# Second norm phase: sums and final scaling moved from the vector to the scalar engine; start-up waits relaxed in the attention and fold phases

A Trainium2 kernel in raw Bass, reviewed for correctness before it was run.

## The reference

~~~python
import numpy as np
import jax
import jax.numpy as jnp
def _softmax(x, axis=-1):
    return jax.nn.softmax(x, axis=axis)
def _gelu(x):
    return jax.nn.gelu(x, approximate=True)
def _silu(x):
    return jax.nn.silu(x)
def _sigmoid(x):
    return jax.nn.sigmoid(x)
def _layernorm(x, axis=-1, eps=1e-5):
    m = jnp.mean(x, axis=axis, keepdims=True)
    v = jnp.var(x, axis=axis, keepdims=True)
    return (x - m) / jnp.sqrt(v + eps)
def _scatter_add(tgt, idx, src, axis=0):
    return tgt.at[idx].add(src)
def _segment_sum(src, seg, n):
    return jax.ops.segment_sum(src, seg, n)
kernel_name = 'mk_conv_preact_d2_conv_nchw32_0c5461'
def setup_inputs(seed: int = 0):
    np.random.seed(seed)
    _w = jnp.asarray
    def _rec_inputs():
        import jax
        import jax.numpy as jnp
        _gk = jax.random.key(seed)
        x = -0.0005207 + 1.001 * jax.random.normal(jax.random.fold_in(_gk, 1), (16, 32, 64, 64), jnp.float32)
        return x
    x = _rec_inputs()
    def _L0_conv_setup():
        import jax, jax.numpy as jnp
        import numpy as np
        KH, KW = (3, 3)
        STRIDE = (1, 1)
        PAD = (1, 1)
        NUM_ITERATIONS = 3
        EPS = 1e-12
        def squash(s, axis=-1):
            n2 = jnp.sum(s * s, axis=axis, keepdims=True)
            return s * n2 / ((1.0 + n2) * jnp.sqrt(n2 + EPS))
        def extract_patches(x, kh, kw, stride, pad):
            N, C, H, W = x.shape
            xp = jnp.pad(x, ((0, 0), (0, 0), (pad[0], pad[0]), (pad[1], pad[1])))
            Ho = (H + 2 * pad[0] - kh) // stride[0] + 1
            Wo = (W + 2 * pad[1] - kw) // stride[1] + 1
            rows = []
            for i in range(kh):
                cols = []
                for j in range(kw):
                    cols.append(xp[:, :, i:i + stride[0] * Ho:stride[0], j:j + stride[1] * Wo:stride[1]])
                rows.append(jnp.stack(cols, axis=-1))
            return jnp.stack(rows, axis=-2)
        key = jax.random.key(seed)
        k1, k2 = jax.random.split(key)
        x = jax.random.normal(k1, (16, 32, 64, 64), dtype=jnp.float32)
        weight = jax.random.normal(k2, (4, 4, KH, KW, 8, 8), dtype=jnp.float32)
        return {'x': x, 'weight': weight}
    _L0_conv_all = _L0_conv_setup()
    _L0_conv_in = {k: v for k, v in _L0_conv_all.items() if k in ('weight', )}
    del _L0_conv_all
    def _L1_conv_setup():
        import jax, jax.numpy as jnp
        import numpy as np
        NUM_HEADS = 8
        N_CHUNKS = 4
        EPS = 1e-05
        def _ln2(x):
            m = x.mean(axis=(1, 2), keepdims=True)
            v = x.var(axis=(1, 2), keepdims=True)
            return (x - m) / jnp.sqrt(v + EPS)
        def _dmha(x, Wr, Wqkv, Wp, bp):
            B, N, _ = x.shape
            xr = x @ Wr.T
            C2 = xr.shape[-1]
            hd = C2 // NUM_HEADS
            qkv = (xr @ Wqkv.T).reshape(B, N, 3, NUM_HEADS, hd).transpose(2, 0, 3, 1, 4)
            n = N // N_CHUNKS
            q = qkv[0].reshape(B, NUM_HEADS, N_CHUNKS, n, hd)
            k = qkv[1].reshape(B, NUM_HEADS, N_CHUNKS, n, hd)
            v = qkv[2].reshape(B, NUM_HEADS, N_CHUNKS, n, hd)
            scale = hd ** (-0.5)
            attn = jnp.einsum('bhcnd,bhcmd->bhcnm', q, k) * scale
            attn = jax.nn.softmax(attn, axis=-1)
            o = jnp.einsum('bhcnm,bhcmd->bhcnd', attn, v)
            o = o.transpose(0, 2, 3, 1, 4).reshape(B, N, C2)
            return o @ Wp.T + bp
        def _mlp(x, W1, b1, W2, b2):
            h = jax.nn.relu(x @ W1.T + b1)
            return h @ W2.T + b2
        key = jax.random.key(seed)
        ks = jax.random.split(key, 8)
        B, C, H, W = (8, 32, 64, 64)
        dim = C * 9
        c2 = dim // 2
        hid = dim // 4
        s = 0.02
        return {'x': jax.random.normal(ks[0], (B, C, H, W), jnp.float32), 'Wr': jax.random.normal(ks[1], (c2, dim), jnp.float32) * s, 'Wqkv': jax.random.normal(ks[2], (3 * c2, c2), jnp.float32) * s, 'Wp': jax.random.normal(ks[3], (dim, c2), jnp.float32) * s, 'bp': jnp.zeros((dim,), jnp.float32), 'W1': jax.random.normal(ks[4], (hid, dim), jnp.float32) * s, 'b1': jnp.zeros((hid,), jnp.float32), 'W2': jax.random.normal(ks[5], (dim, hid), jnp.float32) * s, 'b2': jnp.zeros((dim,), jnp.float32)}
    _L1_conv_all = _L1_conv_setup()
    _L1_conv_in = {k: v for k, v in _L1_conv_all.items() if k in ('Wr', 'Wqkv', 'Wp', 'bp', 'W1', 'b1', 'W2', 'b2', )}
    del _L1_conv_all
    return {
        "x": x,
        "L0_conv_weight": _L0_conv_in["weight"],
        "L1_conv_Wr": _L1_conv_in["Wr"],
        "L1_conv_Wqkv": _L1_conv_in["Wqkv"],
        "L1_conv_Wp": _L1_conv_in["Wp"],
        "L1_conv_bp": _L1_conv_in["bp"],
        "L1_conv_W1": _L1_conv_in["W1"],
        "L1_conv_b1": _L1_conv_in["b1"],
        "L1_conv_W2": _L1_conv_in["W2"],
        "L1_conv_b2": _L1_conv_in["b2"],
    }
def reference(x, L0_conv_weight, L1_conv_Wr, L1_conv_Wqkv, L1_conv_Wp, L1_conv_bp, L1_conv_W1, L1_conv_b1, L1_conv_W2, L1_conv_b2):
    import jax
    import jax.numpy as jnp
    def _L0_conv_ref(x, weight):
        import jax, jax.numpy as jnp
        import numpy as np
        KH, KW = (3, 3)
        STRIDE = (1, 1)
        PAD = (1, 1)
        NUM_ITERATIONS = 3
        EPS = 1e-12
        def squash(s, axis=-1):
            n2 = jnp.sum(s * s, axis=axis, keepdims=True)
            return s * n2 / ((1.0 + n2) * jnp.sqrt(n2 + EPS))
        def extract_patches(x, kh, kw, stride, pad):
            N, C, H, W = x.shape
            xp = jnp.pad(x, ((0, 0), (0, 0), (pad[0], pad[0]), (pad[1], pad[1])))
            Ho = (H + 2 * pad[0] - kh) // stride[0] + 1
            Wo = (W + 2 * pad[1] - kw) // stride[1] + 1
            rows = []
            for i in range(kh):
                cols = []
                for j in range(kw):
                    cols.append(xp[:, :, i:i + stride[0] * Ho:stride[0], j:j + stride[1] * Wo:stride[1]])
                rows.append(jnp.stack(cols, axis=-1))
            return jnp.stack(rows, axis=-2)
        F_out, F_in, kh, kw, out_len, in_len = weight.shape
        N, C, H, W = x.shape
        patches = extract_patches(x, kh, kw, STRIDE, PAD)
        Ho, Wo = (patches.shape[2], patches.shape[3])
        patches = patches.reshape(N, F_in, in_len, Ho, Wo, kh, kw)
        priors = jnp.einsum('nfdhwij,ofijud->nhwofiju', patches, weight)
        priors = priors.reshape(N, Ho, Wo, F_out, F_in * kh * kw, out_len)
        logits = jnp.zeros_like(priors)
        out = None
        for r in range(NUM_ITERATIONS):
            probs = jax.nn.softmax(logits, axis=-3)
            out = jnp.sum(probs * priors, axis=-2, keepdims=True)
            if r != NUM_ITERATIONS - 1:
                out = squash(out)
                logits = logits + jnp.sum(priors * out, axis=-1, keepdims=True)
        out = squash(jnp.squeeze(out, axis=-2))
        out = out.reshape(N, Ho, Wo, F_out * out_len)
        return jnp.transpose(out, (0, 3, 1, 2))
    def _L1_conv_ref(x, Wr, Wqkv, Wp, bp, W1, b1, W2, b2):
        import jax, jax.numpy as jnp
        import numpy as np
        NUM_HEADS = 8
        N_CHUNKS = 4
        EPS = 1e-05
        def _ln2(x):
            m = x.mean(axis=(1, 2), keepdims=True)
            v = x.var(axis=(1, 2), keepdims=True)
            return (x - m) / jnp.sqrt(v + EPS)
        def _dmha(x, Wr, Wqkv, Wp, bp):
            B, N, _ = x.shape
            xr = x @ Wr.T
            C2 = xr.shape[-1]
            hd = C2 // NUM_HEADS
            qkv = (xr @ Wqkv.T).reshape(B, N, 3, NUM_HEADS, hd).transpose(2, 0, 3, 1, 4)
            n = N // N_CHUNKS
            q = qkv[0].reshape(B, NUM_HEADS, N_CHUNKS, n, hd)
            k = qkv[1].reshape(B, NUM_HEADS, N_CHUNKS, n, hd)
            v = qkv[2].reshape(B, NUM_HEADS, N_CHUNKS, n, hd)
            scale = hd ** (-0.5)
            attn = jnp.einsum('bhcnd,bhcmd->bhcnm', q, k) * scale
            attn = jax.nn.softmax(attn, axis=-1)
            o = jnp.einsum('bhcnm,bhcmd->bhcnd', attn, v)
            o = o.transpose(0, 2, 3, 1, 4).reshape(B, N, C2)
            return o @ Wp.T + bp
        def _mlp(x, W1, b1, W2, b2):
            h = jax.nn.relu(x @ W1.T + b1)
            return h @ W2.T + b2
        B, C, H, W = x.shape
        xp = jnp.pad(x, ((0, 0), (0, 0), (1, 1), (1, 1)))
        pat = jnp.stack([xp[:, :, i:i + H, j:j + W] for i in range(3) for j in range(3)], axis=2)
        t = pat.reshape(B, C * 9, H * W).transpose(0, 2, 1)
        t = t + _dmha(_ln2(t), Wr, Wqkv, Wp, bp)
        t = t + _mlp(_ln2(t), W1, b1, W2, b2)
        y = t.transpose(0, 2, 1).reshape(B, C, 9, H, W)
        out = jnp.zeros((B, C, H + 2, W + 2), x.dtype)
        idx = 0
        for i in range(3):
            for j in range(3):
                out = out.at[:, :, i:i + H, j:j + W].add(y[:, :, idx])
                idx += 1
        return out[:, :, 1:H + 1, 1:W + 1]
    def _gn(v, G=16, eps=1e-5):
        B_, C_, H_, W_ = v.shape
        g = v.reshape(B_, G, C_ // G, H_, W_)
        m = jnp.mean(g, axis=(2, 3, 4), keepdims=True)
        s = jnp.var(g, axis=(2, 3, 4), keepdims=True)
        return ((g - m) / jnp.sqrt(s + eps)).reshape(v.shape)
    def _ln_c(v, eps=1e-6):
        m = jnp.mean(v, axis=1, keepdims=True)
        s = jnp.var(v, axis=1, keepdims=True)
        return (v - m) / jnp.sqrt(s + eps)
    def _ln_t(v, eps=1e-5):
        m = jnp.mean(v, axis=-1, keepdims=True)
        s = jnp.var(v, axis=-1, keepdims=True)
        return (v - m) / jnp.sqrt(s + eps)
    def _to_tokens(v):
        B_, C_, H_, W_ = v.shape
        return v.reshape(B_, C_, H_ * W_).transpose(0, 2, 1)
    def _from_tokens(t, like):
        B_, C_, H_, W_ = like.shape
        return t.transpose(0, 2, 1).reshape(B_, C_, H_, W_)
    x = x + _L0_conv_ref(_gn(x), L0_conv_weight)
    x = x + _L1_conv_ref(_gn(x), L1_conv_Wr, L1_conv_Wqkv, L1_conv_Wp, L1_conv_bp, L1_conv_W1, L1_conv_b1, L1_conv_W2, L1_conv_b2)
    return x
_drawn_inputs = setup_inputs
def setup_inputs(seed=0):
    import zlib
    import numpy as np
    out = dict(_drawn_inputs(seed))
    spreads = {'L1_conv_bp': (0.0, 0.881), 'L1_conv_b1': (0.0, 0.8), 'L1_conv_b2': (0.0, 0.87)}
    factors = {'L1_conv_Wr': 8.0,
     'L1_conv_Wqkv': 8.0,
     'L1_conv_Wp': 8.0,
     'L1_conv_W1': 5.332,
     'L1_conv_W2': 4.152}
    for name, (base, spread) in spreads.items():
        noise = np.random.default_rng([zlib.crc32(name.encode()), seed]).standard_normal(out[name].shape)
        drawn = base * np.exp(spread * noise) if base else spread * noise
        out[name] = jnp.asarray(drawn.astype(out[name].dtype))
    for name, factor in factors.items():
        out[name] = (out[name] * factor).astype(out[name].dtype)
    return out
~~~

## The kernel before

This version passed the check below.

Parts that the change does not touch are left out, as marked.

~~~python
from contextlib import ExitStack
import concourse.bass as bass
import numpy as np
from concourse import mybir
F32 = mybir.dt.float32
BF16 = mybir.dt.bfloat16
ALU = mybir.AluOpType
ACT = mybir.ActivationFunctionType
EXP_LN = "natural_log_exp_and_others"
AX_X = mybir.AxisListType.X
C = 32
IMG = 64
PIX = IMG * IMG
PAD = IMG + 2
TAPS = 9
GN_EPS = 1e-5
LN_EPS = 1e-5
SQUASH_EPS = 1e-12
CAPS, CLEN = 4, 8
LANES = 4
CHUNK = 512
CROWS = CHUNK // IMG
BLK = CHUNK // 128
HALF_ROWS = LANES * CROWS + 2
HALF = HALF_ROWS * PAD
ORDER = [4, 5, 0, 1, 2, 3, 8, 6, 7]
POOLED = {4, 5}
BATCHES = [(0, 1, 2, 3), (8,), (4, 5, 6, 7)]
AHEAD = 5
RINGS = 4
HEADS, HD = 8, 18
# ... lines 32 to 39 left out
def norm_phase(nc, ctx, sems, name, src, add, consts, halves, ln_halves=None, total=None):
    rows = src.shape[0]
    tiles = rows // 128
    def sb(n, shape, dt=F32):
        return ctx.enter_context(nc.sbuf_tensor(f"{name}_{n}", shape, dt))
    def sem(n):
        sems.append(nc.alloc_semaphore(f"{name}_{n}"))
        return sems[-1]
    raw = sb("raw", [128, 2, PIX])
    more = sb("more", [128, 2, PIX]) if add is not None else None
    padded = sb("padded", [128, 2, PAD, PAD])
    pairs = sb("pairs", [128, 128])
    stats = sb("stats", [128, TAPS - 1, 6])
    mv = sb("mv", [128, 2])
    work = sb("work", [128, 12])
    mom = sb("mom", [128, 2])
    ps = ctx.enter_context(nc.psum_tensor(f"{name}_ps", [128, 512], F32))
    if ln_halves is not None:
        sample = sb("sample", [128, 128])
        count = sb("count", [128, PIX])
        weighted = sb("weighted", [128, PIX])
        ln_pad = sb("ln_pad", [128, 2, PAD * PAD])
    loaded = [sem("loaded0"), sem("loaded1")]
    fixed = sem("fixed")
    cleared = sem("cleared")
    chain = sem("chain")
    to_pe = sem("to_pe")
    avg = sem("avg")
    to_act = sem("to_act")
    acted = sem("acted")
    images = sem("images")
    stored = [sem("stored0"), sem("stored1")]
    kept = [sem("kept0"), sem("kept1")]
    mats = 2 if ln_halves is not None else 1
    n_load = 2 if add is not None else 1
    n_ln = ln_halves is not None
    block = ctx.enter_context(nc.Block())
    per_load = 16 * (1 + (4 if add is not None else 0))
    def store(sp, t):
        sp.wait_ge(images, t + 1)
        for s in range(4):
            for h in range(2):
# ... lines 82 to 92 left out
    def _(sp):
        sp.dma_start(pairs[:, :], consts["pairs"]).then_inc(fixed, 16)
        if n_ln:
            sp.dma_start(sample[:, :], consts["sample"]).then_inc(fixed, 16)
            sp.dma_start(count[:, :], consts["count"].to_broadcast([128, PIX])).then_inc(fixed, 16)
        for t in range(tiles):
            if t >= 2:
                sp.wait_ge(images, t - 1)
                if add is not None:
                    sp.wait_ge(kept[t % 2], 16 * (t // 2))
# ... lines 103 to 107 left out
                    sp.dma_start(to, v).then_inc(loaded[t % 2], 16)
            if t >= 1:
                store(sp, t - 1)
        store(sp, tiles - 1)
        for p in range(2):
            sp.wait_ge(stored[p], 16 * (16 if n_ln else 8) * ((tiles + 1 - p) // 2))
            if add is not None:
                sp.wait_ge(kept[p], 16 * ((tiles + 1 - p) // 2))
    n_avg = 3 if n_ln else 2
    n_to_act = 2 if n_ln else 1
    n_acted = 4 if n_ln else 2
    @block.tensor
    def _(pe):
        pe.wait_ge(fixed, 16 * (1 + 2 * n_ln))
        for t in range(tiles):
            pe.wait_ge(to_pe, n_avg * t + 1)
            pe.matmul(ps[:, 0:2], pairs[:, :], mv[:, :], start=True, stop=True).then_inc(avg, 1)
            pe.wait_ge(to_pe, n_avg * t + 2)
            pe.matmul(ps[:, 0:1], pairs[:, :], work[:, 1:2], start=True, stop=True).then_inc(avg, 1)
            if n_ln:
                pe.wait_ge(to_pe, n_avg * t + 3)
                pe.matmul(ps[:, 0:2], sample[:, :], mom[:, :], start=True, stop=True).then_inc(avg, 1)
    @block.scalar
    def _(act):
        nc.scalar.preload_act_table_set(EXP_LN)
        act.wait_ge(cleared, 2)
        for t in range(tiles):
            act.wait_ge(to_act, n_to_act * t + 1)
            nc.scalar.activation(work[:, 4:5], work[:, 3:4], ACT.Ln).then_inc(acted, 1)
            act.wait_ge(acted, n_acted * t + 1)
            nc.scalar.activation(work[:, 5:6], work[:, 4:5], ACT.Exp, scale=-0.5).then_inc(acted, 1)
            if n_ln:
                act.wait_ge(to_act, n_to_act * t + 2)
                nc.scalar.activation(work[:, 4:5], work[:, 3:4], ACT.Ln).then_inc(acted, 1)
                act.wait_ge(acted, n_acted * t + 3)
                nc.scalar.activation(work[:, 5:6], work[:, 4:5], ACT.Exp, scale=-0.5).then_inc(acted, 1)
    @block.vector
    def _(dve):
        done = [0]
        def link(ins):
            done[0] += 1
            ins.then_inc(chain, 1)
            dve.wait_ge(chain, done[0])
        def newton():
            link(nc.vector.tensor_tensor(work[:, 7:8], work[:, 5:6], work[:, 5:6], ALU.mult))
            link(nc.vector.tensor_tensor(work[:, 7:8], work[:, 7:8], work[:, 3:4], ALU.mult))
            link(nc.vector.tensor_scalar(work[:, 7:8], work[:, 7:8], -0.5, 1.5, ALU.mult, ALU.add))
            link(nc.vector.tensor_tensor(work[:, 6:7], work[:, 7:8], work[:, 5:6], ALU.mult))
        for p in range(2):
            nc.vector.memset(padded[:, p, :, :], 0.0).then_inc(cleared, 1)
        dve.wait_ge(cleared, 2)
        if n_ln:
            dve.wait_ge(fixed, 48)
        for t in range(tiles):
            p = t % 2
# ... lines 163 to 170 left out
            link(last)
            nc.vector.bn_aggr(mv[:, :], stats[:, :, :].rearrange("p a b -> p (a b)")).then_inc(to_pe, 1)
            dve.wait_ge(avg, n_avg * t + 1)
            link(nc.vector.tensor_copy(work[:, 9:11], ps[:, 0:2]))
            link(nc.vector.tensor_tensor(work[:, 0:1], mv[:, 0:1], work[:, 9:10], ALU.subtract))
            nc.vector.tensor_tensor(work[:, 1:2], work[:, 0:1], work[:, 0:1], ALU.mult).then_inc(to_pe, 1)
            dve.wait_ge(avg, n_avg * t + 2)
            link(nc.vector.tensor_tensor(work[:, 2:3], ps[:, 0:1], work[:, 10:11], ALU.add))
            nc.vector.tensor_scalar(work[:, 3:4], work[:, 2:3], GN_EPS, None, ALU.add).then_inc(to_act, 1)
            dve.wait_ge(acted, n_acted * t + 2)
            newton()
            if t >= 2:
                dve.wait_ge(stored[p], 16 * (16 if n_ln else 8) * (t // 2))
            last = nc.vector.tensor_scalar(
                padded[:, p, 1:IMG + 1, 1:IMG + 1], raw[:, p, :].rearrange("p (a b) -> p a b", b=IMG),
                work[:, 9:10], work[:, 6:7], ALU.subtract, ALU.mult)
            if not n_ln:
                last.then_inc(images, 1)
                continue
            link(last)
            inner = padded[:, p, 1:IMG + 1, 1:IMG + 1]
            w3 = weighted[:, :].rearrange("p (a b) -> p a b", b=IMG)
            c3 = count[:, :].rearrange("p (a b) -> p a b", b=IMG)
            link(nc.vector.tensor_tensor(w3, inner, c3, ALU.mult))
            link(nc.vector.tensor_reduce(mom[:, 0:1], weighted[:, :], AX_X, ALU.add))
            link(nc.vector.tensor_tensor(w3, w3, inner, ALU.mult))
            nc.vector.tensor_reduce(mom[:, 1:2], weighted[:, :], AX_X, ALU.add).then_inc(to_pe, 1)
            dve.wait_ge(avg, n_avg * t + 3)
            link(nc.vector.tensor_copy(work[:, 9:11], ps[:, 0:2]))
            link(nc.vector.tensor_tensor(work[:, 0:1], work[:, 9:10], work[:, 9:10], ALU.mult))
            link(nc.vector.tensor_tensor(work[:, 2:3], work[:, 10:11], work[:, 0:1], ALU.subtract))
            nc.vector.tensor_scalar(work[:, 3:4], work[:, 2:3], LN_EPS, None, ALU.add).then_inc(to_act, 1)
            dve.wait_ge(acted, n_acted * t + 4)
            newton()
            nc.vector.tensor_scalar(
                ln_pad[:, p, :], padded[:, p, :, :].rearrange("p a b -> p (a b)"),
                work[:, 9:10], work[:, 6:7], ALU.subtract, ALU.mult).then_inc(images, 1)
SLOTS = 4 * LANES
def lights(slot, parts, kinds=("squash", "softmax")):
    found = []
    for part in parts:
        for lane in range(LANES):
            starts = [("softmax", r, 8 * r + lane + 1) for r in (0, 1)]
            starts += [("squash", q, 8 * q - 4 + lane + 1) for q in (1, 2)]
            if lane == 0 or part == "C":
                starts.append(("squash", 0, lane - 3))
# ... lines 217 to 246 left out
def routing_phase(nc, ctx, sems, halves, routed, w_sum, w_vote, w_uniform, consts):
    passes = halves.shape[0]
    def sb(n, shape, dt=F32):
        return ctx.enter_context(nc.sbuf_tensor(f"r_{n}", shape, dt))
    def sem(n):
        sems.append(nc.alloc_semaphore(f"r_{n}"))
# ... lines 253 to 287 left out
    pg = [ctx.enter_context(nc.psum_tensor(f"r_pg{i}", [128, CHUNK], F32)) for i in range(RINGS)]
    pl = ctx.enter_context(nc.psum_tensor("r_pl", [128, CHUNK], F32))
    pl9 = ctx.enter_context(nc.psum_tensor("r_pl9", [128, CHUNK], F32))
    ps = ctx.enter_context(nc.psum_tensor("r_ps", [128, CHUNK], F32))
    pt = ctx.enter_context(nc.psum_tensor("r_pt", [128, CHUNK], F32))
# ... lines 293 to 364 left out
    def tap_ap(h, lane, tap):
        i, j = divmod(tap, 3)
        return win[:, h, lane * CROWS + i:lane * CROWS + i + CROWS, j:j + IMG]
    def lanes_of(r, lane):
        return slice(0, LANES) if r == 0 else slice(lane, lane + 1)
    def pixels(tile, r, lane):
        return tile[:, lanes_of(r, lane), :].rearrange("p l (b c) -> p (l b) c", c=C)
    def piece(r, lane, k):
        return parts[:, lanes_of(r, lane), :, k, :].rearrange("p l b c -> p (l b) c")
    def by_capsule(ap):
        return ap.rearrange("p (k o f) -> p k f o", o=CAPS, f=CAPS)
    def over_capsules(ap, k):
        return ap.rearrange("p (k f) -> p k f", f=CAPS).unsqueeze(2).to_broadcast([128, k, CAPS, CAPS])
    block = ctx.enter_context(nc.Block())
    @block.sync
    def _(sp):
        for to, src in ((ws[:, :, :], w_sum), (wu[:, :, :], w_uniform), (ident[:, :], consts["ident"]), (pick[:, :, :], consts["pick"])):
            sp.dma_start(to, src).then_inc(fixed, 16)
        for k in range(4):
            sp.dma_start(wv_f[C * k:C * k + C, :], w_vote).then_inc(fixed, 16)
        with sp.Fori(0, passes // 2) as i:
            for h in range(2):
# ... lines 387 to 397 left out
    def _(pool):
        pool.sem_inc(pooled.sem, pooled.base)
        def slot(p, s, heavy, which):
            if heavy:
                for g in sorted(POOLED, key=ORDER.index):
# ... lines 403 to 406 left out
                    nc.gpsimd.tensor_tensor(
                        prod[:, g, :].rearrange("p (a b) -> p a b", b=IMG),
                        temp[:, rank, :].rearrange("p (a b) -> p a b", b=IMG),
                        tap_ap(p.h, s % LANES, g), ALU.mult).then_inc(pooled.sem, 1)
            for d, kind, r, lane, part in lights(s, "B"):
                if d not in which:
                    continue
                n = p.to(d).n
                if kind == "softmax":
# ... lines 416 to 424 left out
                    nc.gpsimd.tensor_tensor(lo, lo, over_capsules(lz[:, lane, :], 36),
                                            ALU.subtract).then_inc(log_prob[r].sem, 1)
                elif r < 2:
                    left = pixels(rest, r, lane)
                    pool.wait_ge(part0[r].sem, part0[r].at(n, lane + 1))
                    nc.gpsimd.tensor_tensor(left, pixels(vote, r, lane), piece(r, lane, 0), ALU.subtract).then_inc(rest1[r].sem, 1)
                    pool.wait_ge(part1[r].sem, part1[r].at(n, lane + 1))
                    nc.gpsimd.tensor_tensor(piece(r, lane, 2), left, piece(r, lane, 1),
                                            ALU.subtract).then_inc(part2[r].sem, 1)
        run_slots(pool, passes, slot, lambda p: None)
    @block.tensor
    def _(pe):
        pe.sem_inc(reduced.sem, reduced.base)
        pe.wait_ge(fixed, 16 * 8)
        pe.wait_ge(prepared, 1)
        def make(n, s, pos):
            tap = ORDER[pos]
# ... lines 442 to 581 left out
    def _(act):
        for sig in (copied, *sum_copied, *stacked, out_copied, *logit_copied, stored):
            act.sem_inc(sig.sem, sig.base)
        nc.scalar.preload_act_table_set(EXP_LN)
        act.wait_ge(prepared, 1)
        def evacuate(n, kind, r, lane):
            if kind == "squash" and r == 0:
                act.wait_ge(first_sum.sem, first_sum.at(n, lane + 1))
                nc.scalar.mul(sums[:, 0, :], pl9[:, :], 1.0 / CAPS).then_inc(sum_copied[0].sem, 1)
            elif kind == "squash":
                act.wait_ge(reduced.sem, reduced.at(n, 3 * (8 * r - 4 + lane) + 3))
# ... lines 593 to 597 left out
        def first_functions(n, kind, r, lane):
            k = lane + 1
            if kind == "squash":
# ... lines 601 to 603 left out
                nc.scalar.activation(lnorm[:, own, ls, :], norm[:, own, ls, :], ACT.Ln,
                                     bias=eps[:, 0:1]).then_inc(lnormed[r].sem, 1)
                act.wait_ge(lnormed[r].sem, lnormed[r].at(n, k))
                nc.scalar.activation(inv[:, own, ls, :], lnorm[:, own, ls, :], ACT.Exp,
                                     scale=-0.5).then_inc(inverted[r].sem, 1)
            else:
                act.wait_ge(shifted[r].sem, shifted[r].at(n, k))
# ... lines 611 to 673 left out
    def _(dve):
# ... lines 675 to 677 left out
        def link(ins):
            step[0] += 1
            ins.then_inc(chain, 1)
            dve.wait_ge(chain, step[0])
        dve.wait_ge(fixed, 16 * 8)
        link(nc.vector.tensor_copy(wv_0[:, :], wv_f[:, :]))
        link(nc.vector.tensor_tensor(wv_r[:, :], wv_f[:, :], wv_0[:, :], ALU.subtract))
# ... lines 685 to 688 left out
        link(nc.vector.memset(eps[:, :], SQUASH_EPS))
        nc.vector.tensor_copy(ident_b[:, :], ident[:, :]).then_inc(prepared, 1)
        def product(p, s, g):
            use = TAPS * s + ORDER.index(g)
            dve.wait_ge(made.sem, made.at(p.n, use + 1))
            dve.wait_ge(reduced.sem, reduced.at(p.n, 3 * (s - 1) + batch_of[g] + 1))
            nc.vector.tensor_tensor(
                prod[:, g, :].rearrange("p (a b) -> p a b", b=IMG),
                pg[use % RINGS][:, :].rearrange("p (a b) -> p a b", b=IMG),
                tap_ap(p.h, s % LANES, g), ALU.mult).then_inc(products.sem, 1)
        def light_a(n, kind, r, lane, fill):
            k = lane + 1
            if kind == "squash":
# ... lines 702 to 713 left out
                dve.wait_ge(summed[r].sem, summed[r].at(n, k))
                nc.vector.tensor_tensor(s2, c, c, ALU.mult).then_inc(squared[r].sem, 1)
                dve.wait_ge(squared[r].sem, squared[r].at(n, k))
                nc.vector.tensor_reduce(nm, s2.rearrange("p (k u) -> p k u", u=CLEN), AX_X, ALU.add).then_inc(normed[r].sem, 1)
                dve.wait_ge(normed[r].sem, normed[r].at(n, k))
                nc.vector.tensor_scalar(fc, nm, 1.0, None, ALU.add).then_inc(plus1[r].sem, 1)
# ... lines 720 to 723 left out
                dve.wait_ge(recip[r].sem, recip[r].at(n, k))
                nc.vector.tensor_tensor(fc, fc, nm, ALU.mult).then_inc(ratio[r].sem, 1)
                return
            dve.wait_ge(logit_turned[r].sem, logit_turned[r].at(n, k))
            pieces = ((pt[:, :].rearrange("p (k x) -> p k x", x=16), 0, 32),
                      (pl9[:, 0:128].rearrange("p (k x) -> p k x", x=C)[:, :, 0:16], 32, 36))
            for src, a, b in pieces:
                nc.vector.tensor_reduce(top[:, lane, 4 * a:4 * b].rearrange("p (k f) -> p k f", f=CAPS),
                                        src.rearrange("p k (o f) -> p k f o", o=CAPS), AX_X, ALU.max).then_inc(maxed[r].sem, 1)
            fill()
            dve.wait_ge(maxed[r].sem, maxed[r].at(n, 2 * k))
# ... lines 735 to 740 left out
        def light_b(n, kind, r, lane):
# ... lines 742 to 748 left out
            dve.wait_ge(inverted[r].sem, inverted[r].at(n, k))
            nc.vector.tensor_tensor(fc, fc, iv, ALU.mult).then_inc(factor[r].sem, 1)
            dve.wait_ge(factor[r].sem, factor[r].at(n, k))
            f = fc.unsqueeze(2).to_broadcast([128, 16 * (1 if r else LANES), CLEN])
# ... lines 753 to 782 left out
UROWS = 16
UNIT = UROWS * IMG
QB = UNIT // CHUNK
KB = UNIT // 128
QUAD = 4
QUADS = HEADS // QUAD
STEPS = QUADS * QB * KB
WIDE = 2
NARROW = UNIT // BLK
OUTS = WIDE * QB + 1
SIX = [(0, 0), (0, 1), (0, 2), (1, 0), (1, 1), (2, 0)]
KROWS = len(SIX) * HD
NPART = 3
TASKS = {0: (0, "max", 1), 1: (-1, "turn", 3), 2: (-1, "back", 3),
# ... lines 797 to 814 left out
def attention_phase(nc, ctx, sems, halves, ln_halves, mixed, moments, w_r, w_qkv, w_p, consts):
    units = halves.shape[0] * 2
    R = 3 * C
    scale = float(HD) ** -0.5
    spare = nc.dram_tensor("qk_parts", [2, NPART, 2 * C2, UNIT], BF16, kind="Internal").ap()
    max_rows = nc.dram_tensor("max_rows", [2, QUADS, NPART * QUAD * KB, 128], BF16, kind="Internal").ap()
    def sb(n, shape, dt=F32):
        return ctx.enter_context(nc.sbuf_tensor(f"a_{n}", shape, dt))
    def sem(n):
        sems.append(nc.alloc_semaphore(f"a_{n}"))
# ... lines 825 to 847 left out
    RING = 2 * QUAD
# ... lines 849 to 856 left out
    sc = [ctx.enter_context(nc.psum_tensor(f"a_sc{i}", [128, CHUNK], F32)) for i in range(QUAD)]
    mp = [ctx.enter_context(nc.psum_tensor(f"a_mp{i}", [128, CHUNK], F32)) for i in range(2)]
    po = ctx.enter_context(nc.psum_tensor("a_po", [128, CHUNK], F32))
    pm = ctx.enter_context(nc.psum_tensor("a_pm", [128, CHUNK], F32))
# ... lines 861 to 923 left out
    def _(sp):
        for to, src in ((wr_a[:, :, :], w_r[0:128]), (wr_b[:, :, :], w_r[128:C2]), (wq_a[:, :], w_qkv[0:128, :]),
                        (wq_b[:, :], w_qkv[128:C2, :]), (ident[:, :], consts["ident"])):
            sp.dma_start(to, src).then_inc(fixed, 16)
        for q in range(QUADS):
            sp.dma_start(wp[:, q, :, :], w_p[q]).then_inc(fixed, 16)
        def load_window(p):
            image = ln_halves[p.m, :, :].rearrange("c (a b) -> c a b", b=PAD)
# ... lines 932 to 960 left out
        def store_mixed(p, ks):
            rows = mixed[p.n, :, :, :].rearrange("i r x -> (i r) x")
            for k in ks:
                sp.wait_ge(t1_done.sem, t1_done.at(p.n, k + 1))
                if k < OUTS - 1:
                    qb, tile = divmod(k, WIDE)
                    sp.dma_start(rows[128 * tile:128 * tile + 128, CHUNK * qb:CHUNK * qb + CHUNK],
                                 t1[:, k, :]).then_inc(t1_stored[k].sem, 16)
                    continue
                for c in range(BLK):
                    sp.dma_start(rows[128 * WIDE:DIM, NARROW * c:NARROW * c + NARROW],
                                 t1[C * c:C * c + C, k, 0:NARROW]).then_inc(t1_stored[k].sem, 16)
                sp.wait_ge(sq_done.sem, sq_done.at(p.n, OUTS))
                sp.dma_start(moments[:, p.n, :], mo[:, p.h, :]).then_inc(mo_stored[p.h].sem, 16)
        sp.wait_ge(prepared, 1)
        def unit(p, which):
            if 2 in which:
                if 0 in which:
                    sp.wait_ge(v_made.sem, v_made.at(p.n, 3))
                load_window(offset(p, 2))
            if 0 in which:
                load_max(p, 1)
                if -1 in which:
                    sp.wait_ge(t1_done.sem, t1_done.at(p.n, -t1_done.per) if not isinstance(p.n, int) or p.n >= 2 else t1_done.at(0, 1))
# ... lines 985 to 987 left out
            if 2 in which:
                a = offset(p, 2)
                sp.wait_ge(third.sem, third.at(a.n, OUTS))
                for k in range(WIDE):
                    sp.dma_start(spare[a.h, :, 128 * k:128 * k + 128, :].rearrange("r p x -> p r x"),
                                 pieces[:, k, :, :]).then_inc(spared.sem, 16)
                for c in range(BLK):
                    sp.dma_start(spare[a.h, :, 128 * WIDE:2 * C2, NARROW * c:NARROW * c + NARROW].rearrange("r p x -> p r x"),
                                 packed[32 * c:32 * c + 32, :, :]).then_inc(spared.sem, 16)
                sp.wait_ge(spared.sem, spared.at(a.n, 96))
                if 0 in which:
                    sp.wait_ge(score_made.sem, score_made.at(p.n, QUAD * STEPS // 2))
                load_stack(a, 0)
            if 1 in which:
                load_max(p.to(1), 0)
            if 0 in which:
                store_mixed(p, range(WIDE))
            if 2 in which:
                if 0 in which:
                    sp.wait_ge(score_made.sem, score_made.at(p.n, QUAD * STEPS))
# ... lines 1008 to 1014 left out
    def _(pool):
        def unit(p, which):
            for t in sorted(TASKS):
                d, kind, k = TASKS[t]
                if d in which and kind == "qk":
                    n = offset(p, d).n
                    pool.wait_ge(second.sem, second.at(n, k + 1))
                    nc.gpsimd.tensor_tensor(piece(k, 2), left[:, k % 2, 0:width(k)], piece(k, 1),
                                            ALU.subtract).then_inc(third.sem, 1)
        run_units(pool, units, unit)
    @block.tensor
    def _(pe):
        pe.wait_ge(fixed, 16 * 7)
        for i in range(3):
            if i:
                pe.wait_ge(wc_copied, i)
            pe.matmul(pm[0:R, 0:3 * C2], wr_a[:, i, :], wq_a[:, :], start=True, stop=False)
            pe.matmul(pm[0:R, 0:3 * C2], wr_b[:, i, :], wq_b[:, :], start=False, stop=True).then_inc(combined, 1)
        pe.wait_ge(wc_copied, 3)
        pe.wait_ge(prepared, 1)
        def task(p, t, which):
            if t not in TASKS or TASKS[t][0] not in which:
                return
            d, kind, k = TASKS[t]
            own = offset(p, d)
            before = reader_before(t, which)
            if before:
                pe.wait_ge(before[0].sem, before[0].at(p.n, before[1]))
            if kind == "qk":
# ... lines 1044 to 1141 left out
    def _(act):
# ... lines 1143 to 1145 left out
        for i in range(3):
            act.wait_ge(combined, i + 1)
            nc.scalar.copy(wc[:, i, :], pm[0:R, 0:3 * C2]).then_inc(wc_copied, 1)
        act.wait_ge(prepared, 1)
        def task(p, t, which):
            if t not in TASKS or TASKS[t][0] not in which:
# ... lines 1152 to 1168 left out
        def late_task(p, t, which):
# ... lines 1170 to 1176 left out
            elif kind == "out":
# ... lines 1178 to 1180 left out
                nc.scalar.activation(sqr[:, 0:width(k)], t1[:, k, 0:width(k)], ACT.Square,
                                     accum_out=mo[:, own.h, OUTS + k:OUTS + k + 1]).then_inc(sq_done.sem, 1)
        def exponentials(p, t, pair):
            for x in range(2 * pair, 2 * pair + 2):
                k = QUAD * t + x
                act.wait_ge(score_made.sem, score_made.at(p.n, k + 1))
                if x == 0 and not (isinstance(p.n, int) and p.n == 0 and t < 2):
                    act.wait_ge(valued.sem, valued.at(p.n, t - 1))
                nc.scalar.activation(ex[:, k % RING, :], sc[x][:, :], ACT.Exp, scale=scale).then_inc(exped.sem, 1)
        def outputs(p, g):
            act.wait_ge(valued.sem, valued.at(p.n, 8 * g + 8))
# ... lines 1192 to 1206 left out
        run_units(act, units, unit)
    @block.vector
    def _(dve):
        step = [0]
        def link(ins):
            step[0] += 1
            ins.then_inc(chain, 1)
            dve.wait_ge(chain, step[0])
        dve.sem_inc(maxed.sem, maxed.base)
        dve.wait_ge(fixed, 16 * 7)
        nc.vector.memset(ks[96:128, :, :, :], 1.0)
        nc.vector.memset(qs[96:128, :, :, :], 0.0)
        link(nc.vector.memset(va[:, :, :, :, :], 0.0))
        link(nc.vector.memset(va[:, :, :, :, HD:HD + 1], 1.0))
        nc.vector.tensor_copy(ident_b[:, :], ident[:, :]).then_inc(prepared, 1)
        def task(p, t, which):
            if t not in TASKS or TASKS[t][0] not in which:
                return
            d, kind, k = TASKS[t]
            own = offset(p, d)
            n = own.n
            if kind == "qk":
                dve.wait_ge(lead.sem, lead.at(n, k + 1))
                if not (isinstance(n, int) and n == 0 and k < 2):
                    dve.wait_ge(third.sem, third.at(n, k - 1))
                nc.vector.tensor_tensor(left[:, k % 2, 0:width(k)], pm[:, 0:width(k)], piece(k, 0),
                                        ALU.subtract).then_inc(remain.sem, 1)
            elif kind == "turn":
                dve.wait_ge(o_turned.sem, o_turned.at(n, k + 1))
# ... lines 1236 to 1240 left out
            elif kind == "back":
                dve.wait_ge(rb_turned.sem, rb_turned.at(n, k + 1))
                nc.vector.tensor_tensor(on[:, k, :], pm[:, :], oc[:, :], ALU.mult).then_inc(o_normed.sem, 1)
            elif kind == "out":
                dve.wait_ge(out_made.sem, out_made.at(n, k + 1))
# ... lines 1246 to 1252 left out
                nc.vector.scalar_tensor_tensor(out=t1[:, k, 0:width(k)], in0=pm[:, 0:width(k)], scalar=1.0,
                                               in1=patch, op0=ALU.mult, op1=ALU.add,
                                               accum_out=mo[:, own.h, k:k + 1]).then_inc(t1_done.sem, 1)
        def maximum(p, t, x):
            k = 4 * t + x
            dve.wait_ge(max_made.sem, max_made.at(p.n, k + 1))
            nc.vector.tensor_reduce(big[:, x % 2, k // 2:k // 2 + 1], mp[x % 2][:, :],
                                    AX_X, ALU.max).then_inc(maxed.sem, 1)
        def negate(p, quad):
            n = p.n
# ... lines 1263 to 1266 left out
            if not (isinstance(n, int) and n == 0 and quad == 0):
                dve.wait_ge(neg_turned.sem, neg_turned.at(n, quad))
            nc.vector.tensor_scalar(mparts[:, 0, :], top[:, :], -1.0, None, ALU.mult).then_inc(m1.sem, 1)
            dve.wait_ge(m1.sem, m1.at(n, quad + 1))
            nc.vector.scalar_tensor_tensor(out=mleft[:, 0, :], in0=top[:, :], scalar=-1.0, in1=mparts[:, 0, :],
                                           op0=ALU.mult, op1=ALU.subtract).then_inc(m2.sem, 1)
            dve.wait_ge(m2.sem, m2.at(n, quad + 1))
            nc.vector.tensor_copy(mparts[:, 1, :], mleft[:, 0, :]).then_inc(m3.sem, 1)
            dve.wait_ge(m3.sem, m3.at(n, quad + 1))
            nc.vector.tensor_tensor(mparts[:, 2, :], mleft[:, 0, :], mparts[:, 1, :], ALU.subtract).then_inc(negated.sem, 1)
        def unit(p, which):
            for t in range(STEPS):
# ... lines 1279 to 1286 left out
CHUNKS = PIX // CHUNK
ROWS3 = 3 * C
def fold_phase(nc, ctx, sems, mixed, moments, total, result, w_1, w_2, b_1, consts):
    units = mixed.shape[0]
    samples = units // 4
    def sb(n, shape, dt=F32):
        return ctx.enter_context(nc.sbuf_tensor(f"f_{n}", shape, dt))
    def sem(n):
        sems.append(nc.alloc_semaphore(f"f_{n}"))
# ... lines 1296 to 1318 left out
    rstd = sb("rstd", [ROWS3, samples])
    bias = sb("bias", [ROWS3, samples])
    coef = sb("coef", [ROWS3, 2, 2])
    ph = [ctx.enter_context(nc.psum_tensor(f"f_ph{i}", [128, CHUNK], F32)) for i in range(2)]
    pw = [ctx.enter_context(nc.psum_tensor(f"f_pw{i}", [128, CHUNK], F32)) for i in range(2)]
    pf = [ctx.enter_context(nc.psum_tensor(f"f_pf{i}", [128, CHUNK], F32)) for i in range(2)]
    px = ctx.enter_context(nc.psum_tensor("f_px", [128, CHUNK], F32))
    fixed = sem("fixed")
    chain = sem("chain")
    moments_ready = sem("moments_ready")
    averaged = sem("averaged")
    var_ready = sem("var_ready")
    root_ready = sem("root_ready")
    prepared = sem("prepared")
    coef_ready = Signal(sem("coef_ready"), 2)
    loaded = [Signal(sem(f"loaded{h}"), 16 * 7) for h in range(2)]
    h_made = Signal(sem("h_made"), CHUNKS)
    h_done = Signal(sem("h_done"), CHUNKS, 1)
    w_made = Signal(sem("w_made"), CHUNKS)
# ... lines 1338 to 1352 left out
    def _(sp):
        for to, src in ((w1[:, :, :], w_1), (w2[:, :, :], w_2), (b1[:, :], b_1),
                        (sel[:, :, :], consts["sel"]), (mom[:, :, :], moments)):
            sp.dma_start(to, src).then_inc(fixed, 16)
        def load(p):
            for i in range(3):
                src = mixed[bass.ds(4 * p.n, 4), i, :, :].rearrange("u p x -> p u x")
                sp.dma_start(t[:, p.h, i, IMG:IMG + PIX].rearrange("p (u x) -> p u x", u=4),
                             src).then_inc(loaded[p.h].sem, 16)
            image = total[bass.ds(C * p.n, C), :].rearrange("c (q l x) -> c l q x", l=LANES, x=CHUNK)
            for l in range(LANES):
                sp.dma_start(x1[C * l:C * l + C, p.h, :, :], image[:, l, :, :]).then_inc(loaded[p.h].sem, 16)
        def store(p):
            sp.wait_ge(out_done.sem, out_done.at(p.n, 2))
            image = result[bass.ds(C * p.n, C), :].rearrange("c (q l x) -> c l q x", l=LANES, x=CHUNK)
            for l in range(LANES):
                sp.dma_start(image[:, l, :, :], out[C * l:C * l + C, p.h, :, :]).then_inc(stored[p.h].sem, 16)
        sp.wait_ge(prepared, 1)
        load(Pass(0, 0, 0))
        load(Pass(1, 1, 0))
        if samples > 2:
            with sp.Fori(0, samples // 2 - 1) as i:
                for h in range(2):
                    store(Pass(2 * i + h, h, i))
                    load(Pass(2 * i + 2 + h, h, i + 1))
        for h in range(2):
            store(Pass(samples - 2 + h, h, samples // 2 - 1))
# ... lines 1380 to 1382 left out
    def _(pe):
        pe.wait_ge(fixed, 16 * 5)
        pe.wait_ge(moments_ready, 1)
        for i in range(3):
# ... lines 1387 to 1416 left out
        def sample(p):
            for k in range(CHUNKS + 2):
# ... lines 1419 to 1424 left out
                if k >= 2:
                    unhide(p, k - 2)
        pe.wait_ge(prepared, 1)
        in_pairs(pe, sample, peeled=True)
        fold(Pass(samples - 1, 1, samples // 2 - 1), 1)
    @block.scalar
    def _(act):
# ... lines 1432 to 1435 left out
        act.wait_ge(root_ready, 1)
        nc.scalar.activation(root[:, :], lnv[:, :], ACT.Exp, scale=-0.5).then_inc(root_ready, 1)
        act.wait_ge(prepared, 1)
        def sample(p):
            for k in range(CHUNKS):
# ... lines 1441 to 1444 left out
                nc.scalar.activation(hidden[0:HID, first:first + CHUNK], ph[k % 2][0:HID, :], ACT.Relu,
                                     scale=coef[0:HID, p.h, 0:1], bias=coef[0:HID, p.h, 1:2]).then_inc(h_done.sem, 1)
        in_pairs(act, sample)
    @block.gpsimd
# ... lines 1449 to 1464 left out
    @block.vector
    def _(dve):
        step = [0]
        def link(ins):
            step[0] += 1
            ins.then_inc(chain, 1)
            dve.wait_ge(chain, step[0])
        dve.sem_inc(u_done.sem, u_done.base)
        dve.sem_inc(out_done.sem, out_done.base)
        link(nc.vector.memset(ones[:, :], 1.0))
        link(nc.vector.memset(mean_of[:, :], 1.0 / (PIX * DIM)))
        for h in range(2):
            for i in range(3):
                edges = t[:, h, i, :].rearrange("p (a b) -> p a b", b=IMG)
                link(nc.vector.memset(edges[:, 0:PAD:PAD - 1, :], 0.0))
        link(nc.vector.memset(hidden[:, :], 0.0))
        link(nc.vector.memset(hidden[64:ROWS3, IMG:IMG + PIX], 1.0))
        link(nc.vector.memset(u[:, :, :, :], 0.0))
        dve.wait_ge(fixed, 16 * 5)
        link(nc.vector.tensor_reduce(m6[:, :], mom[:, :, :].rearrange("p u (k x) -> p (u k) x", x=OUTS), AX_X, ALU.add))
        nc.vector.tensor_reduce(m2[:, :, :], m6[:, :].rearrange("p (s u k) -> p s k u", u=4, k=2), AX_X,
                                ALU.add).then_inc(moments_ready, 1)
        dve.wait_ge(averaged, 1)
        link(nc.vector.tensor_copy(avg[:, :], px[0:ROWS3, 0:2 * samples]))
        link(nc.vector.tensor_copy(colsum[:, :], px[0:HID, 64:65]))
        mean, square = (avg[:, :].rearrange("p (s k) -> p s k", k=2)[:, :, k] for k in range(2))
        link(nc.vector.tensor_tensor(work[:, :], mean, mean, ALU.mult))
        link(nc.vector.tensor_tensor(work[:, :], square, work[:, :], ALU.subtract))
        nc.vector.tensor_scalar(var[:, :], work[:, :], LN_EPS, None, ALU.add).then_inc(var_ready, 1)
# ... lines 1494 to 1499 left out
        link(nc.vector.tensor_scalar(bias[0:HID, :], work[0:HID, :], colsum[:, 0:1], -1.0, ALU.mult, ALU.mult))
        nc.vector.tensor_scalar(bias[0:HID, :], bias[0:HID, :], b1[:, 0:1], None, ALU.add).then_inc(prepared, 1)
        dve.wait_ge(prepared, 1)
        def finish(p, q):
            if q == 0:
# ... lines 1505 to 1526 left out
def program(nc, x, w_sum, w_vote, w_uniform, w_r, w_qkv, w_p, w_1, b_1, w_2, ident, pick, pairs,
# ... lines 1528 to 1530 left out
    def scratch(name, shape):
        return nc.dram_tensor(name, shape, F32, kind="Internal").ap()
# ... lines 1533 to 1582 left out
def kernel(**inputs):
# ... lines 1584 to 1587 left out
    for name, a in lay_out({k: np.asarray(v) for k, v in inputs.items()}).items():
        a = np.ascontiguousarray(a)
        arrays[f"in_{name}"] = a
        args[name] = nc.dram_tensor(f"in_{name}", a.shape, mybir.dt.from_np(a.dtype), kind="ExternalInput").ap()
    shape = arrays["in_x"].shape
    args["result"] = nc.dram_tensor("out", shape, F32, kind="ExternalOutput").ap()
# ... lines 1594 to 1597 left out
~~~

## The change

In the norm phase that also produces the layer-norm image, the two row sums and the final normalisation move from the vector engine to ScalarE. The sums use `accum_out` on Copy activations, and the normalisation is one Identity activation with `scale` and `bias` taken from `work`. In the attention and fold phases, constant fills start before the weights arrive. DMAs and matmuls then wait only for the preparation they need, so start-up overlaps with loading. An unneeded helper in the routing phase is removed.

~~~diff
--- before.py
+++ after.py
@@ -57,16 +57,18 @@
     if ln_halves is not None:
         sample = sb("sample", [128, 128])
         count = sb("count", [128, PIX])
         weighted = sb("weighted", [128, PIX])
+        squares = sb("squares", [128, PIX])
         ln_pad = sb("ln_pad", [128, 2, PAD * PAD])
     loaded = [sem("loaded0"), sem("loaded1")]
     fixed = sem("fixed")
     cleared = sem("cleared")
     chain = sem("chain")
     to_pe = sem("to_pe")
     avg = sem("avg")
     to_act = sem("to_act")
+    to_sum = sem("to_sum")
     acted = sem("acted")
     images = sem("images")
     stored = [sem("stored0"), sem("stored1")]
     kept = [sem("kept0"), sem("kept1")]
@@ -113,10 +115,10 @@
             sp.wait_ge(stored[p], 16 * (16 if n_ln else 8) * ((tiles + 1 - p) // 2))
             if add is not None:
                 sp.wait_ge(kept[p], 16 * ((tiles + 1 - p) // 2))
     n_avg = 3 if n_ln else 2
-    n_to_act = 2 if n_ln else 1
-    n_acted = 4 if n_ln else 2
+    n_to_act = 3 if n_ln else 1
+    n_acted = 5 if n_ln else 2
     @block.tensor
     def _(pe):
         pe.wait_ge(fixed, 16 * (1 + 2 * n_ln))
         for t in range(tiles):
@@ -136,12 +138,21 @@
             nc.scalar.activation(work[:, 4:5], work[:, 3:4], ACT.Ln).then_inc(acted, 1)
             act.wait_ge(acted, n_acted * t + 1)
             nc.scalar.activation(work[:, 5:6], work[:, 4:5], ACT.Exp, scale=-0.5).then_inc(acted, 1)
             if n_ln:
+                act.wait_ge(to_sum, 2 * t + 1)
+                nc.scalar.activation(ln_pad[:, t % 2, 0:PIX], weighted[:, :], ACT.Copy,
+                                     accum_out=mom[:, 0:1]).then_inc(acted, 1)
+                act.wait_ge(acted, n_acted * t + 3)
+                act.wait_ge(to_sum, 2 * t + 2)
+                nc.scalar.activation(squares[:, :], squares[:, :], ACT.Copy, accum_out=mom[:, 1:2]).then_inc(to_pe, 1)
                 act.wait_ge(to_act, n_to_act * t + 2)
                 nc.scalar.activation(work[:, 4:5], work[:, 3:4], ACT.Ln).then_inc(acted, 1)
-                act.wait_ge(acted, n_acted * t + 3)
+                act.wait_ge(acted, n_acted * t + 4)
                 nc.scalar.activation(work[:, 5:6], work[:, 4:5], ACT.Exp, scale=-0.5).then_inc(acted, 1)
+                act.wait_ge(to_act, n_to_act * t + 3)
+                nc.scalar.activation(ln_pad[:, t % 2, :], padded[:, t % 2, :, :].rearrange("p a b -> p (a b)"),
+                                     ACT.Identity, scale=work[:, 6:7], bias=work[:, 8:9]).then_inc(images, 1)
     @block.vector
     def _(dve):
         done = [0]
         def link(ins):
@@ -177,8 +188,10 @@
             dve.wait_ge(avg, n_avg * t + 2)
             link(nc.vector.tensor_tensor(work[:, 2:3], ps[:, 0:1], work[:, 10:11], ALU.add))
             nc.vector.tensor_scalar(work[:, 3:4], work[:, 2:3], GN_EPS, None, ALU.add).then_inc(to_act, 1)
             dve.wait_ge(acted, n_acted * t + 2)
+            if n_ln and t:
+                dve.wait_ge(images, t)
             newton()
             if t >= 2:
                 dve.wait_ge(stored[p], 16 * (16 if n_ln else 8) * (t // 2))
             last = nc.vector.tensor_scalar(
@@ -190,22 +203,20 @@
             link(last)
             inner = padded[:, p, 1:IMG + 1, 1:IMG + 1]
             w3 = weighted[:, :].rearrange("p (a b) -> p a b", b=IMG)
             c3 = count[:, :].rearrange("p (a b) -> p a b", b=IMG)
-            link(nc.vector.tensor_tensor(w3, inner, c3, ALU.mult))
-            link(nc.vector.tensor_reduce(mom[:, 0:1], weighted[:, :], AX_X, ALU.add))
-            link(nc.vector.tensor_tensor(w3, w3, inner, ALU.mult))
-            nc.vector.tensor_reduce(mom[:, 1:2], weighted[:, :], AX_X, ALU.add).then_inc(to_pe, 1)
+            nc.vector.tensor_tensor(w3, inner, c3, ALU.mult).then_inc(to_sum, 1)
+            dve.wait_ge(to_sum, 2 * t + 1)
+            nc.vector.tensor_tensor(squares[:, :].rearrange("p (a b) -> p a b", b=IMG), w3, inner,
+                                    ALU.mult).then_inc(to_sum, 1)
             dve.wait_ge(avg, n_avg * t + 3)
             link(nc.vector.tensor_copy(work[:, 9:11], ps[:, 0:2]))
             link(nc.vector.tensor_tensor(work[:, 0:1], work[:, 9:10], work[:, 9:10], ALU.mult))
             link(nc.vector.tensor_tensor(work[:, 2:3], work[:, 10:11], work[:, 0:1], ALU.subtract))
             nc.vector.tensor_scalar(work[:, 3:4], work[:, 2:3], LN_EPS, None, ALU.add).then_inc(to_act, 1)
-            dve.wait_ge(acted, n_acted * t + 4)
+            dve.wait_ge(acted, n_acted * t + 5)
             newton()
-            nc.vector.tensor_scalar(
-                ln_pad[:, p, :], padded[:, p, :, :].rearrange("p a b -> p (a b)"),
-                work[:, 9:10], work[:, 6:7], ALU.subtract, ALU.mult).then_inc(images, 1)
+            nc.vector.tensor_scalar(work[:, 8:9], work[:, 9:10], work[:, 6:7], -1.0, ALU.mult, ALU.mult).then_inc(to_act, 1)
 SLOTS = 4 * LANES
 def lights(slot, parts, kinds=("squash", "softmax")):
     found = []
     for part in parts:
@@ -370,10 +381,8 @@
     def pixels(tile, r, lane):
         return tile[:, lanes_of(r, lane), :].rearrange("p l (b c) -> p (l b) c", c=C)
     def piece(r, lane, k):
         return parts[:, lanes_of(r, lane), :, k, :].rearrange("p l b c -> p (l b) c")
-    def by_capsule(ap):
-        return ap.rearrange("p (k o f) -> p k f o", o=CAPS, f=CAPS)
     def over_capsules(ap, k):
         return ap.rearrange("p (k f) -> p k f", f=CAPS).unsqueeze(2).to_broadcast([128, k, CAPS, CAPS])
     block = ctx.enter_context(nc.Block())
     @block.sync
@@ -971,9 +980,8 @@
                     sp.dma_start(rows[128 * WIDE:DIM, NARROW * c:NARROW * c + NARROW],
                                  t1[C * c:C * c + C, k, 0:NARROW]).then_inc(t1_stored[k].sem, 16)
                 sp.wait_ge(sq_done.sem, sq_done.at(p.n, OUTS))
                 sp.dma_start(moments[:, p.n, :], mo[:, p.h, :]).then_inc(mo_stored[p.h].sem, 16)
-        sp.wait_ge(prepared, 1)
         def unit(p, which):
             if 2 in which:
                 if 0 in which:
                     sp.wait_ge(v_made.sem, v_made.at(p.n, 3))
@@ -994,8 +1002,10 @@
                 for c in range(BLK):
                     sp.dma_start(spare[a.h, :, 128 * WIDE:2 * C2, NARROW * c:NARROW * c + NARROW].rearrange("r p x -> p r x"),
                                  packed[32 * c:32 * c + 32, :, :]).then_inc(spared.sem, 16)
                 sp.wait_ge(spared.sem, spared.at(a.n, 96))
+                if 1 not in which:
+                    sp.wait_ge(prepared, 1)
                 if 0 in which:
                     sp.wait_ge(score_made.sem, score_made.at(p.n, QUAD * STEPS // 2))
                 load_stack(a, 0)
             if 1 in which:
@@ -1030,9 +1040,8 @@
                 pe.wait_ge(wc_copied, i)
             pe.matmul(pm[0:R, 0:3 * C2], wr_a[:, i, :], wq_a[:, :], start=True, stop=False)
             pe.matmul(pm[0:R, 0:3 * C2], wr_b[:, i, :], wq_b[:, :], start=False, stop=True).then_inc(combined, 1)
         pe.wait_ge(wc_copied, 3)
-        pe.wait_ge(prepared, 1)
         def task(p, t, which):
             if t not in TASKS or TASKS[t][0] not in which:
                 return
             d, kind, k = TASKS[t]
@@ -1212,13 +1221,13 @@
             step[0] += 1
             ins.then_inc(chain, 1)
             dve.wait_ge(chain, step[0])
         dve.sem_inc(maxed.sem, maxed.base)
-        dve.wait_ge(fixed, 16 * 7)
         nc.vector.memset(ks[96:128, :, :, :], 1.0)
         nc.vector.memset(qs[96:128, :, :, :], 0.0)
         link(nc.vector.memset(va[:, :, :, :, :], 0.0))
         link(nc.vector.memset(va[:, :, :, :, HD:HD + 1], 1.0))
+        dve.wait_ge(fixed, 16 * 7)
         nc.vector.tensor_copy(ident_b[:, :], ident[:, :]).then_inc(prepared, 1)
         def task(p, t, which):
             if t not in TASKS or TASKS[t][0] not in which:
                 return
@@ -1324,8 +1333,9 @@
     pf = [ctx.enter_context(nc.psum_tensor(f"f_pf{i}", [128, CHUNK], F32)) for i in range(2)]
     px = ctx.enter_context(nc.psum_tensor("f_px", [128, CHUNK], F32))
     fixed = sem("fixed")
     chain = sem("chain")
+    edged = sem("edged")
     moments_ready = sem("moments_ready")
     averaged = sem("averaged")
     var_ready = sem("var_ready")
     root_ready = sem("root_ready")
@@ -1366,9 +1376,9 @@
             sp.wait_ge(out_done.sem, out_done.at(p.n, 2))
             image = result[bass.ds(C * p.n, C), :].rearrange("c (q l x) -> c l q x", l=LANES, x=CHUNK)
             for l in range(LANES):
                 sp.dma_start(image[:, l, :, :], out[C * l:C * l + C, p.h, :, :]).then_inc(stored[p.h].sem, 16)
-        sp.wait_ge(prepared, 1)
+        sp.wait_ge(edged, 6)
         load(Pass(0, 0, 0))
         load(Pass(1, 1, 0))
         if samples > 2:
             with sp.Fori(0, samples // 2 - 1) as i:
@@ -1470,14 +1480,14 @@
             ins.then_inc(chain, 1)
             dve.wait_ge(chain, step[0])
         dve.sem_inc(u_done.sem, u_done.base)
         dve.sem_inc(out_done.sem, out_done.base)
-        link(nc.vector.memset(ones[:, :], 1.0))
-        link(nc.vector.memset(mean_of[:, :], 1.0 / (PIX * DIM)))
         for h in range(2):
             for i in range(3):
                 edges = t[:, h, i, :].rearrange("p (a b) -> p a b", b=IMG)
-                link(nc.vector.memset(edges[:, 0:PAD:PAD - 1, :], 0.0))
+                nc.vector.memset(edges[:, 0:PAD:PAD - 1, :], 0.0).then_inc(edged, 1)
+        link(nc.vector.memset(ones[:, :], 1.0))
+        link(nc.vector.memset(mean_of[:, :], 1.0 / (PIX * DIM)))
         link(nc.vector.memset(hidden[:, :], 0.0))
         link(nc.vector.memset(hidden[64:ROWS3, IMG:IMG + PIX], 1.0))
         link(nc.vector.memset(u[:, :, :, :], 0.0))
         dve.wait_ge(fixed, 16 * 5)
~~~

## The check

The check is the build for the chip, then a run in the instruction-level simulator with its race detector on. The run must end, and the outputs must be finite and agree with the reference within bounds. The ways it can end:

A. it passes
B. a data race: two accesses to the same memory (SBUF, PSUM or DRAM) that nothing orders, a PSUM bank conflict among them
C. a semaphore race: a wait that different increments can meet, or an increment or clear that is not ordered with a wait and can change what the wait sees
D. deadlock or hang: instructions wait on each other for ever, whether the build finds the cycle, the simulator stops, or the run times out
E. NaN or inf turns up in an output or on the way
F. wrong values: finite, but they differ from the reference by more than the check allows
G. a read of memory that was never written or still holds another tile's data, or an access out of bounds
H. the build refuses the kernel: no space, an operand or instruction that the hardware rules do not allow, or a check of the builder such as low-precision accumulation
I. the chip stops the program with an error

## The review, before the run

**Semaphore counts in the LN norm, tile t.**
- `acted`: Ln 5t+1, Exp 5t+2, Copy 5t+3, Ln 5t+4, Exp 5t+5. The vector waits at 5t+2 and 5t+5, and ScalarE's own waits at 5t+1, 5t+3 and 5t+4, all match `n_acted = 5`.
- `to_act`: three vector increments, matching `n_to_act = 3`. `to_sum`: two per tile.
- `to_pe`: the third increment now comes from ScalarE. Its 3t+3 follows the vector's 3t+2 through PE, `avg`, the vector and `to_act`. The vector's 3t+4 follows `dve.wait_ge(avg, n_avg * t + 3)`. No wait can be met by the wrong increment.
- `images`: ScalarE only in this phase. The first norm keeps its old counts.
- No cycle: each engine waits only on work issued earlier in the chain.

**Buffers.**
- `weighted`: Copy completes (`acted` 5t+3) before `to_pe`, and the vector passes `avg` 3t+3 before the next tile's write. The overlapping vector read is harmless.
- `squares`: the in-place Copy waits for `to_sum` 2t+2, and reuse is closed by the same `avg` wait.
- `mom`: both columns are written before `to_pe`. The next write follows the matmul's `avg`.
- `ln_pad`: it takes the discarded Copy output, then the real image. Tile t−2's stores are finished because the vector waits `stored[p]` before the `to_sum` that releases ScalarE (t=2: 256 = 16 DMAs × 16).
- `work[:, 6:7]`, `work[:, 8:9]`, `padded`: Identity of tile t−1 may still read them, but `if n_ln and t: dve.wait_ge(images, t)` precedes `newton()` and the next `padded` write. Earlier vector writes in the tile touch only columns 0–3 and 9–10.
- `ps`: the third matmul overwrites `ps[:, 0:2]` after the vector's linked read, which precedes `to_sum`.
- SBUF: `squares` adds 16 KiB. The phase totals about 186 kB per partition, under roughly 208 KiB.

**Operands and numerics.**
- `accum_out` and pointer scale/bias already appear with Square and Relu. Per the Trainium skill's "ScalarE: Activation LUTs", copy and identity are fillers in every table set.
- x·r − m·r replaces (x−m)·r, a rounding-level difference. The border becomes −m·r, as before.

**Attention.**
- `load_stack` writes 108 rows, overlapping the fill of `ks[96:128]`, so SP must be ordered after that fill before the first one. SP's wait for `prepared` sits under `2 in which` and `1 not in which`. It works if the prologue opens with a trip holding 2 without 1; SP program order then covers later trips. `run_units` is not shown.
- `load_window` touches nothing the fills write.
- PE lost its own wait. It reads `ks`/`qs` after the stack DMA, and `va` after ScalarE work that still follows `act.wait_ge(prepared, 1)`. Transposes with `ident_b` follow vector or ScalarE results that come after `prepared`. First qk matmuls need only `wc`, the window and `wc_copied`.
- The early vector fills rely on the barrier between phases, as the norm's and fold's opening memsets already do.

**Fold.**
- Six edge fills give `edged` = 6 before SP loads. The loads write only `IMG:IMG+PIX`.
- PE still waits for `prepared`, a later increment from the in-order vector engine. The unlinked `ks` fill already relied on this.

**Routing.** `by_capsule` has no visible caller; an omitted one would raise a NameError at build.

**Least trusted:** `if 1 not in which` in attention. If no prologue trip satisfied it, SP would not wait for `prepared` before the stack DMA. The condition is so specific that it very likely names the first trip.

A 83%, B 6%, C 1%, D 2%, E 1%, F 2%, G 1%, H 4%, I 0%

Forecast: A

## The result

The version passed the check.

## Which parts matter

Each of these was run through the same check:

- the change without its part at lines 117 to 181 (from `n_to_act = 2 if n_ln else 1`) of the kernel before: deadlocked ("DeadlockException: Deadlock detected! / simulate(): machine quiescent with 64 timeline(s) still parked — deadlock: /   core 0 I-10963: parked on SemWait { wait: SyncWait { sync_type: semaphore, id: 110, ant_name: Some("n2_images"), wait_mode: sem_ge_imm, wait_value: Some(1), wait_reg: None }, receive_overhead_ns: 0 }")
- the change without its part at lines 194 to 375 (from `link(nc.vector.tensor_tensor(w3, inner, c3, ALU.mult))`) of the kernel before: deadlocked ("DeadlockException: Deadlock detected! / simulate(): machine quiescent with 54 timeline(s) still parked — deadlock: /   core 0 I-10963: parked on SemWait { wait: SyncWait { sync_type: semaphore, id: 110, ant_name: Some("n2_images"), wait_mode: sem_ge_imm, wait_value: Some(1), wait_reg: None }, receive_overhead_ns: 0 }")
- the change without its part at lines 1370 to 1479 (from `sp.wait_ge(prepared, 1)`) of the kernel before: passed the check

## Why

The run passed, with the race detector on. The riskiest part is the handshake in the norm phase with `ln_halves`, where work moved between two engines.

**Counts.** Per tile, ScalarE raises `acted` five times and `images` once. The vector raises `to_act` three times and `to_sum` twice. `n_to_act = 3` and `n_acted = 5` match, and each wait's offset follows. The third `to_pe` increment moved to the second Copy. It cannot be confused with a neighbour, because the vector's next `to_pe` stands behind `dve.wait_ge(avg, n_avg * t + 3)`.

Two runs show that both halves are needed. The parked line shown in each is a wait for `n2_images` to reach 1. By the code this is SP's `sp.wait_ge(images, t + 1)` in `store(sp, 0)`, reached after the loads of tile 1. The rest of each chain is read from the code.

- Without lines 117 to 181, the vector reaches `dve.wait_ge(avg, n_avg * t + 3)` on tile 0, before its second `to_act` increment. PE's third `to_pe` wait stands before the matmul that would raise `avg`. The Copy that gives the third `to_pe` is gone, so nobody supplies it. The Identity that raises `images` is gone too.
- Without lines 194 to 375, ScalarE reaches `act.wait_ge(to_sum, 2 * t + 1)` before its first Copy, and the old vector code never raises `to_sum`. The vector passes `avg`, then waits for `acted` to reach 4, before its own `images` increment. `acted` stands at 2.

**Reuse while ScalarE still reads.** Identity reads `padded[:, t % 2, :, :]`, `work[:, 6:7]` and `work[:, 8:9]` after the vector has moved to the next tile. The wait `if n_ln and t:` / `dve.wait_ge(images, t)` stands before `newton()`, which rewrites column 6. Without it, the vector would still have `dve.wait_ge(acted, n_acted * t + 2)`, met by an Exp that follows the Identity in ScalarE's program order; whether that alone would pass the check was not run. The bias sits in column 8. Column 9 is overwritten by `tensor_copy(work[:, 9:11], ps[:, 0:2])` before the `images` wait, so a pointer operand there would have raced (not run).

**Discarded Copy output.** The first Copy writes into `ln_pad[:, t % 2, 0:PIX]`, which Identity later overwrites. ScalarE's own `act.wait_ge(acted, n_acted * t + 3)` orders the two. DMAs of tile t−2 are done because the vector waits on `stored[p]` before it raises the `to_sum` that releases the Copy.

**Sum buffers.** `weighted`, `squares` and `mom` are written for the next tile only after the vector or ScalarE has passed work that depends on the third `avg` of the tile. Within the tile, the in-place Copy of `squares` waits for the second `to_sum`. Giving the squares their own buffer lets the vector form them while ScalarE still reads `weighted`. Multiplying in place, as the old code did, would have raced with that read (not run).

**Fold.** Two halves times three values of `i` give six edge fills, matching `sp.wait_ge(edged, 6)`. With this part left out the check still passes, so the rest does not need it.

**Attention.** SP's wait moved behind `if 1 not in which:`, before `load_stack`. As far as the printed lines show, the moved fills and the dropped PE wait rest on vector program order, on the `prepared` waits that SP and ScalarE keep, and on data dependencies.

**Not settled.** No run isolates the attention part or the `images` wait on the vector. The two deadlocks show only that the halves belong together, not that each wait is needed.

## On a chip

The pass does not show how close ScalarE's `accum_out` sums over 4096 elements and the x·r − m·r form come on silicon, nor whether the change saves time; nothing shown measures either. The Trainium skill's "ScalarE: Activation LUTs" says a function missing from the active table set yields wrong results without a fault, but it also lists copy and identity as present in every set, so that risk looks small.

## The review in hindsight

The forecast was right. Two steps decided it. One was writing out `acted` as 5t+1 to 5t+5 and placing the third `to_pe` between the vector's own. The other was naming `if n_ln and t: dve.wait_ge(images, t)` as a wait that keeps `newton()` and the next `padded` write behind the Identity. The two deadlocked runs agree with the pairing of engines that it counted out.

Its check of columns, "Earlier vector writes in the tile touch only columns 0–3 and 9–10", is the exact question for this kind of move, and it holds in the printed lines.

The attention part was left as the place of least trust, with the reason stated: `run_units` is not among the printed lines. The pass is consistent with its reading of `if 1 not in which`, but no run tests that wait. The sentence "`load_stack` writes 108 rows" is an inference from `KROWS`, since that body is left out, and was stated as fact. It changed nothing in the outcome.

## What to carry to other kernels

When work moves from one engine to another, recount every shared semaphore per tile and change all offsets together: leaving out either half here stopped the run on the first tile. A deadlock report may show a far-off waiter, here a wait on `n2_images`, so walk back through the code to the increment that no engine supplies. Then list each operand that the new engine reads late, pointer scalars included, and check that a wait which depends on that read stands before its next write.
